# A change to a kernel

A Trainium2 kernel in raw Bass. Each change is traced through the code before it is run; then its result is given, and at the end why.

## The inputs

From the reference program:

~~~python
kernel_name = 'mk_cond_seq_d2_seqx_r8_58cd03'
~~~

The reference program's inputs, by name, type and shape:

~~~text
x: float32 [2, 512, 128]
cond_1024: float32 [2, 128]
L0_cond_ln1_g: float32 [128]
L0_cond_ln1_b: float32 [128]
L0_cond_ln2_g: float32 [128]
L0_cond_ln2_b: float32 [128]
L0_cond_ada_w: float32 [128, 768]
L0_cond_ada_b: float32 [768]
L0_cond_grid_wq: float32 [128, 128]
L0_cond_grid_wk: float32 [128, 128]
L0_cond_grid_wv: float32 [128, 128]
L0_cond_grid_wo: float32 [128, 128]
L0_cond_reg_wq: float32 [128, 128]
L0_cond_reg_wk: float32 [128, 128]
L0_cond_reg_wv: float32 [128, 128]
L0_cond_reg_wo: float32 [128, 128]
L0_cond_ent_wq: float32 [128, 128]
L0_cond_ent_wk: float32 [128, 128]
L0_cond_ent_wv: float32 [128, 128]
L0_cond_ent_wo: float32 [128, 128]
L0_cond_sem_wq: float32 [128, 128]
L0_cond_sem_wk: float32 [128, 128]
L0_cond_sem_wv: float32 [128, 128]
L0_cond_sem_wo: float32 [128, 128]
L0_cond_fus_wg: float32 [512, 4]
L0_cond_fus_bg: float32 [4]
L0_cond_fus_wo: float32 [128, 128]
L0_cond_ffn_w1: float32 [128, 512]
L0_cond_ffn_w2: float32 [512, 128]
L0_cond_ffn_w3: float32 [128, 512]
L1_cond_norm_g: float32 [128]
L1_cond_norm_b: float32 [128]
L1_cond_Wq: float32 [128, 128]
L1_cond_bq: float32 [128]
L1_cond_Wk: float32 [128, 128]
L1_cond_bk: float32 [128]
L1_cond_Wv: float32 [128, 128]
L1_cond_bv: float32 [128]
L1_cond_emb_W: float32 [128, 256]
L1_cond_emb_b: float32 [256]
L1_cond_sn_g: float32 [128]
L1_cond_sn_b: float32 [128]
L1_cond_out_W: float32 [128, 128]
L1_cond_out_b: float32 [128]
~~~

## The kernel

This version passes the check below. Parts that the changes do not touch are left out, as marked.

~~~python
from contextlib import ExitStack
import concourse.bass as bass
from concourse import mybir
F32 = mybir.dt.float32
BF16 = mybir.dt.bfloat16
ALU = mybir.AluOpType
ACT = mybir.ActivationFunctionType
AX = mybir.AxisListType
P = 128
B, S, D = 2, 512, 128
T = B * S
NT = T // P
QT = S // P
H, DH = 16, 8
G = 4
NG = H // G
F = 512
FT = F // P
# ... lines 19 to 41 stand in the diff
            return ctx.enter_context(nc.sbuf_tensor(name, shape, dt))
        def sem(name):
            return ctx.enter_context(nc.semaphore(name))
        qk_dram = [[nc.dram_tensor(f"qk_{t}{s}", [B * NG, G, DH, TERMS, S], BF16).ap() for s in "kq"] for t in "gs"]
        x_sb = sb("x_sb", [P, NT, D])
        pa = sb("pa", [P, A_END])
# ... lines 48 to 55 stand in the diff
        vb = sb("vb", [P, 4, QT, G, VW])
        prod = sb("prod", [P, 5 * NT * D])
        parts_mem = sb("parts", [P, 4, 3, B, S], BF16)
        kv = sb("kv", [P, 5, 2, NT, D])
        ql = sb("ql", [P, 2, NT, D])
        o_sb = sb("o_sb", [P, 2, QT, B * NG + 1, G * DH])
# ... lines 62 to 68 stand in the diff
        bst = sb("bst", [P, NT, 6])
        rstd = sb("rstd", [P, 4, NT])
# ... lines 71 to 77 left out
        ls = sb("ls", [P, 5 * NT * H])
        lsm = sb("lsm", [P, 2, NT * H])
        wop = sb("wop", [P, B, 4, D + 4])
        a_buf = parts_mem[:, :, :, :, :].rearrange("p a b c d -> p (a b c d)")[:, 0:8192].bitcast(F32) \
# ... lines 82 to 85 left out
        pv = prod[:, :].rearrange("p (n t d) -> p n t d", n=5, t=NT)
        o_loc = pv[:, 1:4:2]
        woT_sb = oev[:, :].rearrange("p (i c) -> p i c", i=4)
# ... lines 89 to 95 stand in the diff
        th = kvf[:, 4096:5120].rearrange("p (n s) -> p n s", n=2)
        hv = kvf[:, 5120:6144].rearrange("p (n s) -> p n s", n=2)
# ... lines 98 to 116 left out
        OUT_BANKS = ((0, 1, 7), (2, 3, 4), (0, 1, 6), (0, 1, 7))
        OW = D + 4
        LAST = ((0, 1, 7), (2, 3, 4))
        ps = ctx.enter_context(nc.psum_tensor("ps", [P, 8, 512], F32))
        def bank(i):
            return ps[:, i, :]
        names = """warm_in warmed x0_in x1_in pa_in wqk_in wb_in wo_in wc_in rw_in cst_in grid0_out sem0_out
# ... lines 124 to 129 left out
          var3 rstd3 xh3_ready xT3 nx3 qv_mm k_mm q_max qv_ready q_exp k_max k_exp kt_mm kt_sb ctx_mm ctx_sb qT qT_sb
          yl_mm var4 rstd4 xh4_ready xT4 h4 h4_tanh u4 z_mm o_ready gb_ready""".split()
# ... lines 132 to 138 stand in the diff
                count[0] += 1
                ins.then_inc(s, 1)
                eng.wait_ge(s, count[0])
# ... lines 142 to 145 left out
        def _(sp):
            xs = x.rearrange("b (t p) d -> b p t d", p=P)
            sp.dma_start(x_sb[:, 0:QT, :], xs[0]).then_inc(sm["x0_in"], 16)
            sp.dma_start(pa[:, :], pk_a).then_inc(sm["pa_in"], 16)
            sp.dma_start(x_sb[:, QT:NT, :], xs[1]).then_inc(sm["x1_in"], 16)
            sp.dma_start(wb[:, 0:512], pk_b[:, 0:512]).then_inc(sm["wqk_in"], 16)
# ... lines 152 to 159 stand in the diff
            def parts_out(i):
                b, n = i // 4, i % 4
                ty, side = n // 2, n % 2
                dst = qk_dram[ty][side].rearrange("(b g) h d j q -> b (g h d) j q", b=B)[b]
                runs = ((5, 1, 0), (3, 2, 0), (0, 3, 0)) if side else ((0, 3, 0), (3, 2, 1), (5, 1, 2))
                for k, (j0, c, first) in enumerate(runs):
                    sp.wait_ge(sm[f"part{k + 1}"], i + 1)
                    src = parts_mem[:, n, first:first + (c if side else 1), b, :]
                    sp.dma_start(dst[:, j0:j0 + c, :], src if side else src.broadcast_to([P, c, S])) \
# ... lines 169 to 183 stand in the diff
                    far = P - 1 - edge
                    end = (NT - 1) * (edge > 0)
                    for dst, src in ((kv[to:to + BULK, slot], kv[at:at + BULK, 1]),
                                     (kv[to + BULK:to + P - 1, slot], kv[at + BULK:at + P - 1, 1]),
                                     (kv[edge:edge + 1, slot, :, tile_to:tile_to + NT - 1],
                                      kv[far:far + 1, 1, :, tile_at:tile_at + NT - 1]),
                                     (kv[edge:edge + 1, slot, :, end], kv[edge:edge + 1, 1, :, end])):
# ... lines 191 to 197 stand in the diff
            sp.wait_ge(qk_out[1][0], OUTS)
            load(1, 0)
            for i in range(4, 8):
# ... lines 201 to 221 stand in the diff
                sp.dma_start(dst[:, pair], x_sb[:, 2 * pair:2 * pair + 2, :]).then_inc(sm["out_done"], 16)
            sp.wait_ge(sm["out_done"], 16 * (NT // 2))
        @block.gpsimd
        def _(gp):
            link = chainer(gp, sm["gp_chain"])
            link(gp.memset(mhalf[:, :], -0.5))
            def inv_std(k, eps, t0, t1, var, ready):
                gp.wait_ge(*var)
                link(gp.tensor_scalar(rstd[:, k, t0:t1], mv[:, k, t0:t1, 1], eps, None, ALU.add))
                gp.tensor_tensor(rstd[:, k, t0:t1], rstd[:, k, t0:t1], mhalf[:, t0:t1], ALU.pow).then_inc(ready, 1)
            for b in range(B):
                inv_std(0, 1e-6, QT * b, QT * (b + 1), (sm["var1"], b + 1), sm["rstd1"])
            gp.memset(vb[:, :, :, :, :], 1.0).then_inc(sm["ones_set"], 1)
            gp.wait_ge(sm["nx_ready"], 2)
# ... lines 236 to 249 stand in the diff
                ins = gp.tensor_tensor(pv[:, n], kv[:, n, 0], ql[:, 0 if n < 3 else 1], ALU.mult)
            link(ins)
            pg = prod[:, :].rearrange("p (g d) -> p g d", d=DH)
            link(gp.tensor_tensor(pg[:, :, 0:4], pg[:, :, 0:4], pg[:, :, 4:8], ALU.add))
            link(gp.tensor_tensor(pg[:, :, 0:2], pg[:, :, 0:2], pg[:, :, 2:4], ALU.add))
# ... lines 255 to 284 stand in the diff
            link(gp.tensor_tensor(cgb, cond, rw[:, R_OB:R_OB + P].unsqueeze(1).broadcast_to([P, B, D]), ALU.mult))
            for b in range(B):
                inv_std(1, 1e-6, QT * b, QT * (b + 1), (sm["var2"], b + 1), sm["rstd2"])
            for b in range(B):
                inv_std(2, 1e-5, QT * b, QT * (b + 1), (sm["var3"], b + 1), sm["rstd3"])
                t = slice(QT * b, QT * (b + 1))
                gp.wait_ge(sm["x2_done"], b + 1)
# ... lines 292 to 295 left out
        def max_evac(act, step, par):
            act.wait_ge(sm["mt_ready"], step + 1)
            act.activation(mrow[:, par, :], bank(7)[0:3 * G, 0:S // 2].bitcast(BF16), ACT.Copy).then_inc(sm["mt_evac"], 1)
        @block.scalar
        def _(act):
            link = chainer(act, sm["act_chain"])
            act.sem_inc(sm["st_free"], 2)
# ... lines 303 to 320 left out
            for t in range(NT):
                act.wait_ge(sm["tok_mm"], t + 1)
                bk = bank(2 + t % 4)
# ... lines 324 to 332 left out
            for j in range(NT, 3 * NT):
                act.wait_ge(sm["tok_mm"], j + 1)
                src = bank(2 + j % 4)
                if j < 2 * NT:
                    dst = kv[:, 1:4:2, :, j - NT, :]
                    act.activation(dst, src.rearrange("p (n a d) -> p n a d", n=2, a=2), ACT.Copy).then_inc(sm["tok_act"], 1)
# ... lines 339 to 341 left out
                if j == 15:
                    max_evac(act, 0, 0)
            def o_evac(n):
# ... lines 345 to 377 stand in the diff
                act.activation(nT[:, b, :], bank((5, 0)[b]), ACT.Identity, scale=ga[:, 1, b:b + 1],
# ... lines 379 to 393 left out
            def q_exp(b):
                act.wait_ge(sm["q_max"], b + 1)
                qb = q_sb[:, QT * b:QT * (b + 1), :]
                act.activation(qb, qb, ACT.Exp).then_inc(sm["q_exp"], 1)
# ... lines 398 to 444 left out
        def _(dve):
            link = chainer(dve, sm["dve_chain"])
# ... lines 447 to 461 left out
            dve.tensor_copy(silb[:, :, :], sil[:, 2, :].unsqueeze(2).broadcast_to([P, B, P])).then_inc(sm["silb_ready"], 1)
# ... lines 463 to 475 left out
            dve.tensor_tensor(ba[:, :, :], ba[:, :, :], ada[:, 3:6, :], ALU.add).then_inc(sm["ga_ready"], 1)
# ... lines 477 to 480 left out
            dve.tensor_scalar(gr[:, :, D:2 * D], gr[:, :, D:2 * D], 0.5, None, ALU.mult).then_inc(sm["gr_ready"], 1)
            for i in range(9):
                if i < 8:
# ... lines 484 to 487 left out
                    dve.scalar_tensor_tensor(resid[i % 3], bank(4 + n), SCALE if n % 2 else 1.0, parts_mem[:, n, 0, b, :],
                                             ALU.mult, ALU.subtract).then_inc(sm["resid1"], 1)
                if i >= 1:
                    b, n = (i - 1) // 4, (i - 1) % 4
                    dve.wait_ge(sm["resid1"], i)
# ... lines 493 to 519 stand in the diff
                dve.reciprocal(orec[:, :].unsqueeze(2), t7[:, :, DH:DH + 1]).then_inc(sm["o_rec"], 1)
# ... lines 521 to 527 stand in the diff
                i, n, bk = ((0, 3, 6), (3, 1, 7))[k // 3]
                src = bank(bk)[:, 0:n * (D + 4)].rearrange("p (i c) -> p i c", i=n)
# ... lines 530 to 538 left out
                if k == 5:
                    ins.then_inc(sm["fold_sb"], 1)
                    dve.wait_ge(sm["fold_sb"], 1)
# ... lines 542 to 576 stand in the diff
                dve.wait_ge(sm["p_mm"], 2 * (k + 1))
# ... lines 578 to 586 left out
            def x1_pair(k):
                g = gate[:, k]
                dve.wait_ge(sm["gate_exp"], k + 1)
# ... lines 590 to 592 left out
                for m in range(8):
# ... lines 594 to 597 left out
                    src = bank(OUT_BANKS[k][j])[:, OW * i:OW * i + D] if i < 3 else \
# ... lines 599 to 608 left out
            def xhat(k, b, src, var, inv, ready):
                dve.wait_ge(inv, b + 1)
                dve.wait_ge(var, b + 1)
                for t in range(QT):
                    normalise(k, QT * b + t, xh[:, QT * b + t, :], src[:, t, :]).then_inc(ready, 1)
# ... lines 614 to 619 left out
            def stats2(b):
                dve.wait_ge(sm["x1_step"], 16 * (b + 1))
# ... lines 622 to 634 stand in the diff
                dve.scalar_tensor_tensor(hv[:, n % 2], th[:, n % 2], 1.0, bank(2 + 2 * (n % 2)), ALU.add, ALU.mult) \
# ... lines 636 to 638 left out
                dve.tensor_tensor(u_sb[:, f, b, :], hv[:, n % 2], bank(3 + 2 * (n % 2)), ALU.mult).then_inc(sm["u_ready"], 1)
            def x2(b):
# ... lines 641 to 644 left out
                dve.tensor_tensor(tiles(b), tiles(b), hb, ALU.add).then_inc(sm["x2_done"], 1)
# ... lines 646 to 649 left out
            def k_max(b):
# ... lines 651 to 654 left out
                dve.tensor_tensor(k[:, 2:3], pa[:, C_BK:C_BK + 1], k[:, 1:2], ALU.subtract).then_inc(sm["k_max"], 1)
# ... lines 656 to 748 left out
        def _(pe):
            pe.sem_inc(sm["ot_ready"], 1)
            pe.sem_inc(sm["a_free"], 2)
# ... lines 752 to 778 left out
            def token_product(j, halves=(0, 1)):
                dst = bank(2 + j % 4)
# ... lines 781 to 791 left out
                side, c = (nxb, 512 * (1 + j // NT)) if j < 2 * NT else (nxs, 1280)
# ... lines 793 to 816 left out
            def fold():
                pe.wait_ge(sm["woT_sb"], 1)
                for i in range(4):
                    dst = bank(6 + i // 3)[:, (D + 4) * (i % 3):(D + 4) * (i % 3 + 1)]
                    pe.matmul(dst[:, 0:D], woT_sb[:, i, :], wc[:, W_FWO:W_FWO + D], start=True, stop=True)
# ... lines 822 to 849 stand in the diff
                    ins = pe.matmul(bank(6)[VW * h:VW * (h + 1), q], vb[:, u, kt, h, :],
                                    a_buf[:, kt % 2, h, q], start=kt == 0 and half == 0, stop=kt == QT - 1 and half == 1)
# ... lines 852 to 869 stand in the diff
            pe.wait_ge(sm["gr_ready"], 1)
# ... lines 871 to 877 stand in the diff
                    if step == 0 and r == 7:
# ... lines 879 to 889 stand in the diff
                    pe.wait_ge(sm["loc_out"], 1)
                    pe.wait_ge(sm["s_max"], 16 * STEPS)
                elif t == QT:
                    pe.wait_ge(sm["o_norm"], STEPS + 1)
                elif t not in (1, QT + 1):
                    pe.wait_ge(sm["oT_sb"], t - 1)
                def tile(ty):
                    first = b * NG + 1
                    return o_sb[:, ty, q, first:first + NG, :].rearrange("p g c -> p (g c)")
                srcs = [tile(0), o_loc[:, 0, t, :], o_loc[:, 1, t, :], tile(1)]
                for i, src in enumerate(srcs):
                    ins = pe.transpose(bank((t % 2, 5 + t % 2 * 2)[b])[:, P * i:P * (i + 1)], src, ident)
                ins.then_inc(sm["oT"], 1)
            def out_product(t):
                k, j = t // 2, t % 2
                pe.wait_ge(sm["oT_sb"], (QT, QT, NT, NT)[k])
                if k == 0:
                    pe.wait_ge(sm["o_norm"], STEPS)
                elif k >= 2:
                    pe.wait_ge(sm["x1_step"], 8 if k == 2 else 24)
                    pe.wait_ge(sm["o_evac"], STEPS + 1)
                for i in range(4):
                    bk, c = (OUT_BANKS[k][j], OW * i) if i < 3 else (OUT_BANKS[k][2], OW * j)
# ... lines 913 to 960 stand in the diff
                if n >= 2:
# ... lines 962 to 1017 left out
            def xT2(b):
                pe.wait_ge(sm["oT_sb"], NT)
# ... lines 1020 to 1022 left out
            def xT4(b):
# ... lines 1024 to 1030 stand in the diff
            pe.wait_ge(sm["x1_step"], 8)
            pe.wait_ge(sm["o_evac"], STEPS + 1)
# ... lines 1033 to 1037 left out
            pe.wait_ge(sm["oT_sb"], NT)
# ... lines 1039 to 1087 left out
def _constants():
    import numpy as np
# ... lines 1090 to 1097 stand in the diff
        kside[3 * t + 1] = -s * at
        kside[3 * t + 2] = s
# ... lines 1100 to 1115 stand in the diff
        if t % QT == 0:
# ... lines 1117 to 1124 stand in the diff
    from concourse.bass_utils import run_bass_kernel_spmd as run
# ... lines 1126 to 1132 stand in the diff
    cond = a["cond_1024"]
    cols = np.stack([l0["ln1_g"], l0["ln2_g"], l1["sn_g"], l0["ln1_b"], l0["ln2_b"], l1["sn_b"], l1["norm_g"], l1["norm_b"],
                     l1["bk"], cond[0], cond[1], block(ab, 1), block(ab, 4), block(eb, 0), block(ab, 0), block(ab, 3),
                     block(eb, 1)], 1)
    pk_a = np.concatenate([cols, block(aw, 1), block(aw, 4), block(ew, 0), block(aw, 0), block(aw, 3), block(ew, 1),
                           block(aw, 2), block(aw, 5), eye, hmask, lmask], 1)
    pk_b = np.concatenate([l0["grid_wk"], l0["grid_wq"], l0["sem_wk"], l0["sem_wq"],
# ... lines 1140 to 1142 left out
    w2 = l0["ffn_w2"].reshape(FT, P, D).transpose(1, 0, 2).reshape(P, FT * D)
    pk_c = np.concatenate([l0["grid_wo"], l0["reg_wo"], l0["ent_wo"], l0["sem_wo"], l0["fus_wo"], fwg,
# ... lines 1145 to 1151 stand in the diff
    args.append(nc.dram_tensor("out", (B, S, D), F32, kind="ExternalOutput").ap())
    program(nc, *args)
    r = run(nc, [arrays], core_ids=[0])
    return r.results[0]["out"]
~~~

## The check

Each version is built for the chip and then run in the instruction-level simulator with its race detector on. The run must end, and the outputs must be finite and agree with the reference within bounds. A version can fail by a data race, a semaphore race, a deadlock, NaN or inf, wrong values, a read of memory that it has not written, or a refusal by the build. The simulator fills memory that was never written with NaN and refuses most reads of bytes that still belong to an earlier tile.

## Change 1, to the kernel above

~~~diff
--- before.py
+++ after.py
@@ -19,23 +19,27 @@
 SCALE = 1.0 / DH ** 0.5
 TERMS = 6
 DATA = TERMS * DH
-MROW = 64
+HALF = P // 2
+BIAS = 3 * QT
+MROW = DATA + BIAS
+PARTS = 3
+CROWS = HALF - DATA
 OUTS = 16 * 2 * 3
-LOADS = 16 * (2 + 1)
-ROWS = MROW + 3 * G
+LOADS = 16 * 2 * 2
 STEPS = 2 * B * NG
 VW = 32
 WARM = 20
-LOOPED = STEPS // 4 - 1
 T_AT = (5, 7, 9, 11)
-O_AT = (6, 7)
+O_AT = (10, 11)
 BULK = 112
+HEADS = (1, 0, 3, 2)
+LOC_SOFT = 3
 C_GAIN, C_BIAS, C_NG, C_NB, C_BK, C_COND, C_ADA, C_END = 0, 3, 6, 7, 8, 9, 11, 17
 A_W, A_GW, A_ID, A_HM, A_LM, A_END = (C_END + n for n in (0, 768, 1024, 1152, 1280, 1304))
 R_G, R_BQ, R_BV, R_OB, R_COND, R_FB, R_END = 0, 256, 384, 512, 640, 896, 900
 W_WO, W_FWO, W_FWG, W_W1, W_W3, W_W2, W_QV, W_K, W_OUT, W_END = (
     0, 512, 640, 656, 1168, 1680, 2192, 2448, 2576, 2704)
-def program(nc, x, pk_a, pk_b, pk_c, rows, cst_bf, stk_c, stk_o, out):
+def program(nc, x, pk_a, pk_b, pk_c, rows, cst_bf, stk_c, out):
     ctx = ExitStack()
     with ctx:
         def sb(name, shape, dt=F32):
@@ -48,8 +52,8 @@
         wb = sb("wb", [P, 1536])
         wc = sb("wc", [P, W_END])
         rw = sb("rw", [P, R_END])
-        cb = sb("cb", [P, 2 * P], BF16)
-        stk = sb("stk", [ROWS, 4, 2, G, S], BF16)
+        cb = sb("cb", [P, 6 * P], BF16)
+        stk = sb("stk", [P, 4, 2, G // 2, S], BF16)
         nxb = sb("nx", [P, B, S])
         nxs = sb("nxs", [P, B, S])
         vc = sb("vc", [P, 2, B * NG, QT, G * DH])
@@ -62,7 +66,7 @@
         oev = sb("oev", [P, S])
         mneg = sb("mneg", [P, 2, G * QT])
         mres = sb("mres", [P, 2, G * QT])
-        mprt = sb("mprt", [P, 2, QT, 3, G], BF16)
+        mprt = sb("mprt", [P, 2, QT, G, PARTS], BF16)
         mrow = sb("mrow", [G * 3, 2, S], BF16)
         orec = sb("orec", [P, QT * G])
         mv = sb("mv", [P, 4, NT, 2])
@@ -89,7 +93,11 @@
         ident = pa[:, A_ID:A_ID + P]
         hmask = pa[:, A_HM:A_HM + P]
         lmask = pa[:, A_LM:A_LM + 3 * NT]
-        ident_b, diag_b = cb[:, 0:P], cb[:, P:2 * P]
+        ident_b = cb[:, 0:P]
+        def ident_h(half, f):
+            return cb[HALF * half:HALF * (half + 1), P * (2 + f):P * (3 + f)]
+        def diag_h(half, f):
+            return cb[HALF * half:HALF * (half + 1), P * (4 + f):P * (5 + f)]
         oT_sb = kvf[:, 0:2048].rearrange("p (n i c) -> p n i c", n=QT, i=4)
         xh = kvf[:, 2048:3072].rearrange("p (t d) -> p t d", t=NT)
         nT = kvf[:, 3072:4096].rearrange("p (b s) -> p b s", b=B)
@@ -132,7 +140,7 @@
         sm = {n: sem(n) for n in names}
         load_done = [sem(f"load_done{u}") for u in range(4)]
         v_done = [sem(f"v_done{u}") for u in range(4)]
-        m_done = [sem(f"m_done{u}") for u in range(4)]
+        m_done = [[sem(f"m_done{u}_{p}") for p in range(2)] for u in range(4)]
         def chainer(eng, s):
             count = [0]
             def link(ins):
@@ -152,8 +160,8 @@
             sp.dma_start(rw[:, :], rows).then_inc(sm["rw_in"], 16)
             sp.dma_start(wb[:, 512:1536], pk_b[:, 512:1536]).then_inc(sm["wb_in"], 16)
             stk_r = stk[:, :, :, :, :].rearrange("r a b c d -> r (a b c d)")
-            sp.dma_start(stk_r[DATA:MROW, :], stk_c).then_inc(sm["cst_in"], 16)
-            sp.dma_start(stk_r[MROW:ROWS, :], stk_o).then_inc(sm["cst_in"], 16)
+            for half in range(2):
+                sp.dma_start(stk_r[HALF * half + DATA:HALF * (half + 1), :], stk_c).then_inc(sm["cst_in"], 16)
             sp.dma_start(cb[:, :], cst_bf).then_inc(sm["cst_in"], 16)
             sp.dma_start(wc[:, 0:W_W1], pk_c[:, 0:W_W1]).then_inc(sm["wo_in"], 16)
             sp.dma_start(wc[:, W_W1:W_END], pk_c[:, W_W1:W_END]).then_inc(sm["wc_in"], 16)
@@ -169,15 +177,17 @@
                         .then_inc(qk_out[ty][b], 16)
             def load(u, bg):
                 for side in range(2):
-                    src = qk_dram[u % 2][side].rearrange("n h d j q -> n (d j) h q")
-                    sp.dma_start(stk[0:DATA, u, side, :, :], src[bass.ds(bg, 1)].rearrange("o r h q -> (o r) h q")) \
-                        .then_inc(load_done[u], 16)
-                sp.dma_start(stk[MROW:ROWS, u, 1, :, :].rearrange("r h q -> r (h q)"), stk_o[:, G * S:2 * G * S]) \
-                    .then_inc(load_done[u], 16)
-            def max_rows(step, u):
+                    src = qk_dram[u % 2][side].rearrange("n (p s) d j q -> n s (d j) p q", s=2)
+                    for half in range(2):
+                        sp.dma_start(stk[HALF * half:HALF * half + DATA, u, side, :, :], src[bg, half]) \
+                            .then_inc(load_done[u], 16)
+            def max_rows(step):
+                u = step % 4
                 sp.wait_ge(sm["mt_evac"], step + 1)
-                sp.dma_start(stk[MROW:ROWS, u, 1, :, :],
-                             mrow[:, u % 2, :].unsqueeze(1).broadcast_to([3 * G, G, S])).then_inc(m_done[u], 16)
+                for h in HEADS:
+                    at = HALF * (h % 2) + MROW
+                    sp.dma_start(stk[at:at + PARTS, u, 1, h // 2, :],
+                                 mrow[PARTS * h:PARTS * (h + 1), u % 2, :]).then_inc(m_done[u][h // 2], 16)
             def neighbours():
                 sp.wait_ge(sm["tok_act"], 3 * NT)
                 for slot, to, at, edge, tile_to, tile_at in ((0, 1, 0, 0, 1, 0), (2, 0, 1, P - 1, 0, 1)):
@@ -191,7 +201,6 @@
                         sp.dma_start(dst, src).then_inc(sm["kv_moved"], 16)
             for i in range(3):
                 parts_out(i)
-            sp.wait_ge(sm["cst_in"], 48)
             sp.wait_ge(qk_out[0][0], OUTS)
             load(0, 0)
             parts_out(3)
@@ -201,21 +210,16 @@
                 parts_out(i)
             for u in range(2, 4):
                 load(u, 1)
-            max_rows(0, 0)
+            max_rows(0)
             neighbours()
             for ty in range(2):
                 sp.wait_ge(qk_out[ty][1], OUTS)
-            def steps(it, last):
-                for u in range(4):
-                    n = 4 * it + u
-                    if not (last and u == 3):
-                        max_rows(n + 1, (u + 1) % 4)
-                    if not last:
-                        sp.wait_ge(sm["a_free"], 2 + 4 * (n + 1))
-                        load(u, 2 * (it + 1) + u // 2)
-            with sp.Fori(0, LOOPED) as it:
-                steps(it, False)
-            steps(LOOPED, True)
+            for n in range(STEPS):
+                if n + 1 < STEPS:
+                    max_rows(n + 1)
+                if n + 4 < STEPS:
+                    sp.wait_ge(sm["a_free"], 2 + 4 * (n + 1))
+                    load(n % 4, (n + 4) // 2)
             for pair in range(NT // 2):
                 sp.wait_ge(sm["o_ready"], pair + 1)
                 dst = out.rearrange("b (n t p) d -> p (b n) t d", n=2, p=P)
@@ -236,14 +240,30 @@
             for par in range(2):
                 gp.tensor_copy(nxs[:, :, par::2], nxb[:, :, 1 - par::2]).then_inc(sm["nxs_ready"], 1)
             l5 = ls[:, :].rearrange("p (n c) -> p n c", n=5)
-            def spread_v(u, bg):
-                gp.tensor_copy(vb[:, u, :, :, 0:DH].rearrange("p k h (o c) -> p o k h c", o=1),
-                               vc[:, u % 2, bass.ds(bg, 1)].rearrange("p o k (h c) -> p o k h c", h=G)) \
-                    .then_inc(v_done[u], 1)
+            def spread_v(n):
+                u, bg = n % 4, n // 2
+                gp.tensor_copy(vb[:, u, :, :, 0:DH].rearrange("p k h c -> p k h c"),
+                               vc[:, u % 2, bg].rearrange("p k (h c) -> p k h c", h=G)).then_inc(v_done[u], 1)
+            def split(step):
+                par = step % 2
+                m = mneg[:, par, :].rearrange("p (q h) -> p q h", h=G)
+                r = mres[:, par, :].rearrange("p (q h) -> p q h", h=G)
+                gp.wait_ge(sm["s_max"], 16 * (step + 1))
+                if step >= 2:
+                    gp.wait_ge(sm["mt_ready"], step - 1)
+                gp.tensor_copy(mprt[:, par, :, :, 0], m).then_inc(sm["split_step"], 1)
+                gp.wait_ge(sm["split_step"], 3 * step + 1)
+                gp.tensor_tensor(r, m, mprt[:, par, :, :, 0], ALU.subtract).then_inc(sm["split_step"], 1)
+                gp.wait_ge(sm["split_step"], 3 * step + 2)
+                gp.tensor_copy(mprt[:, par, :, :, 1], r).then_inc(sm["split_step"], 1)
+                gp.wait_ge(sm["split_step"], 3 * step + 3)
+                gp.tensor_tensor(mprt[:, par, :, :, 2], r, mprt[:, par, :, :, 1], ALU.subtract).then_inc(sm["m_split"], 1)
             gp.wait_ge(sm["ones_set"], 1)
             gp.wait_ge(sm["tok_act"], 2 * NT)
-            for u in range(4):
-                spread_v(u, u // 2)
+            for n in range(4):
+                spread_v(n)
+            split(0)
+            split(1)
             gp.wait_ge(sm["tok_act"], 4 * NT)
             gp.wait_ge(sm["kv_moved"], 16 * 8)
             for n in range(5):
@@ -255,30 +275,43 @@
             link(gp.tensor_tensor(ls[:, :].unsqueeze(2), pg[:, :, 0:1], pg[:, :, 1:2], ALU.add))
             lr = ls[:, 0:3 * NT * H].rearrange("p (n h) -> p n h", h=H)
             gp.tensor_tensor(lr, lr, lmask.unsqueeze(2).broadcast_to([P, 3 * NT, H]), ALU.add).then_inc(sm["loc_scores"], 1)
-            with gp.Fori(0, LOOPED) as it:
-                for u in range(4):
-                    gp.wait_ge(sm["a_free"], 2 + 4 * (4 * it + u + 1))
-                    spread_v(u, 2 * (it + 1) + u // 2)
-            gp.wait_ge(sm["loc_max"], 1)
-            gp.tensor_tensor(l5[:, 0:3, :], l5[:, 0:3, :], lsm[:, 0:1, :].broadcast_to([P, 3, NT * H]), ALU.subtract)
-            gp.tensor_tensor(l5[:, 3:5, :], l5[:, 3:5, :], lsm[:, 1:2, :].broadcast_to([P, 2, NT * H]), ALU.subtract) \
-                .then_inc(sm["loc_soft"], 1)
-            gp.wait_ge(sm["loc_exp"], 1)
-            link(gp.tensor_tensor(lsm[:, :, :], l5[:, 0:4:3, :], l5[:, 1:5:3, :], ALU.add))
-            gp.tensor_tensor(lsm[:, 0, :], lsm[:, 0, :], l5[:, 2, :], ALU.add).then_inc(sm["loc_sum"], 1)
-            for n in range(5):
+            def local_weights(n):
                 w = ls[:, n * NT * H:(n + 1) * NT * H].unsqueeze(2).broadcast_to([P, NT * H, DH])
-                ins = gp.tensor_tensor(pv[:, n].rearrange("p t (h d) -> p (t h) d", d=DH),
-                                       kv[:, n, 1].rearrange("p t (h d) -> p (t h) d", d=DH), w, ALU.mult)
-            link(ins)
-            link(gp.tensor_tensor(pv[:, 0], pv[:, 0], pv[:, 1], ALU.add))
-            gp.tensor_tensor(o_loc[:, 0], pv[:, 0], pv[:, 2], ALU.add)
-            link(gp.tensor_tensor(o_loc[:, 1], pv[:, 3], pv[:, 4], ALU.add))
-            gp.wait_ge(sm["loc_inv"], 4)
-            for a in range(2):
-                o8 = o_loc[:, a].rearrange("p t (h d) -> p (t h) d", d=DH)
-                ins = gp.tensor_tensor(o8, o8, lsm[:, a, :].unsqueeze(2).broadcast_to([P, NT * H, DH]), ALU.mult)
-            ins.then_inc(sm["loc_out"], 1)
+                link(gp.tensor_tensor(pv[:, n].rearrange("p t (h d) -> p (t h) d", d=DH),
+                                      kv[:, n, 1].rearrange("p t (h d) -> p (t h) d", d=DH), w, ALU.mult))
+            def local_part(n):
+                if n == LOC_SOFT:
+                    gp.wait_ge(sm["loc_max"], 1)
+                    gp.tensor_tensor(l5[:, 0:3, :], l5[:, 0:3, :], lsm[:, 0:1, :].broadcast_to([P, 3, NT * H]), ALU.subtract)
+                    gp.tensor_tensor(l5[:, 3:5, :], l5[:, 3:5, :], lsm[:, 1:2, :].broadcast_to([P, 2, NT * H]),
+                                     ALU.subtract).then_inc(sm["loc_soft"], 1)
+                elif n == LOC_SOFT + 2:
+                    gp.wait_ge(sm["loc_exp"], 1)
+                    link(gp.tensor_tensor(lsm[:, :, :], l5[:, 0:4:3, :], l5[:, 1:5:3, :], ALU.add))
+                    gp.tensor_tensor(lsm[:, 0, :], lsm[:, 0, :], l5[:, 2, :], ALU.add).then_inc(sm["loc_sum"], 1)
+                    local_weights(0)
+                elif n == LOC_SOFT + 3:
+                    local_weights(1)
+                    local_weights(2)
+                elif n == LOC_SOFT + 4:
+                    local_weights(3)
+                    local_weights(4)
+                elif n == LOC_SOFT + 5:
+                    link(gp.tensor_tensor(pv[:, 0], pv[:, 0], pv[:, 1], ALU.add))
+                    gp.tensor_tensor(o_loc[:, 0], pv[:, 0], pv[:, 2], ALU.add)
+                    link(gp.tensor_tensor(o_loc[:, 1], pv[:, 3], pv[:, 4], ALU.add))
+                elif n == LOC_SOFT + 6:
+                    gp.wait_ge(sm["loc_inv"], 1)
+                    for a in range(2):
+                        o8 = o_loc[:, a].rearrange("p t (h d) -> p (t h) d", d=DH)
+                        ins = gp.tensor_tensor(o8, o8, lsm[:, a, :].unsqueeze(2).broadcast_to([P, NT * H, DH]), ALU.mult)
+                    ins.then_inc(sm["loc_out"], 1)
+            for n in range(STEPS - 2):
+                if n + 4 < STEPS:
+                    gp.wait_ge(sm["a_free"], 2 + 4 * (n + 1))
+                    spread_v(n + 4)
+                split(n + 2)
+                local_part(n)
             gp.wait_ge(sm["rw_in"], 16)
             cond = rw[:, R_COND:R_COND + 256].rearrange("p (b d) -> p b d", b=B)
             gp.tensor_scalar(cgh, cond, 0.5, None, ALU.mult)
@@ -345,33 +378,30 @@
                 act.wait_ge(sm["a_free"], 4 * n + 2)
                 act.wait_ge(sm["ot_ready"], n + 1)
                 act.activation(oev[:, :], bank(6), ACT.Copy).then_inc(sm["o_evac"], 1)
-            def steps(it, last):
-                for u in range(4):
-                    n = 4 * it + u
-                    for kt in range(QT):
-                        act.wait_ge(sm["a_free"], 4 * n + kt + 1)
-                        for p in range(2):
-                            act.wait_ge(sm["st_ready"], 8 * n + 2 * kt + p + 1)
-                            act.activation(a_buf[:, kt % 2, 2 * p:2 * p + 2, :], ps[:, 2 + 2 * p:4 + 2 * p, :], ACT.Exp) \
-                                .then_inc(sm["st_free"], 1)
-                            if kt == 0 and p == 1:
-                                o_evac(n)
-                            if kt == 2 and p == 1 and not (last and u == 3):
-                                max_evac(act, n + 1, (u + 1) % 2)
-                        if last and u == 0 and kt == 1:
-                            act.wait_ge(sm["loc_soft"], 1)
-                            act.activation(ls[:, :], ls[:, :], ACT.Exp).then_inc(sm["loc_exp"], 1)
-                        if last and u == 3 and kt == 2:
-                            gate_exp(0)
+            def step(n):
+                for kt in range(QT):
+                    act.wait_ge(sm["a_free"], 4 * n + kt + 1)
+                    for p in range(2):
+                        act.wait_ge(sm["st_ready"], 8 * n + 2 * kt + p + 1)
+                        act.activation(a_buf[:, kt % 2, 2 * p:2 * p + 2, :], ps[:, 2 + 2 * p:4 + 2 * p, :], ACT.Exp) \
+                            .then_inc(sm["st_free"], 1)
+                        if kt == 0 and p == 1:
+                            o_evac(n)
+                        if kt == 1 and p == 0 and n + 1 < STEPS:
+                            max_evac(act, n + 1, (n + 1) % 2)
+                    if n == LOC_SOFT + 1 and kt == 0:
+                        act.wait_ge(sm["loc_soft"], 1)
+                        act.activation(ls[:, :], ls[:, :], ACT.Exp).then_inc(sm["loc_exp"], 1)
+                    if n == STEPS - 1 and kt == 3:
+                        gate_exp(0)
             def gate_exp(k):
                 act.wait_ge(sm["logits"], k + 1)
                 act.activation(gate[:, k], gate[:, k], ACT.Exp).then_inc(sm["gate_exp"], 1)
             act.wait_ge(sm["grid1_out"], OUTS)
             act.wait_ge(sm["sem1_out"], OUTS)
             act.wait_ge(sm["primed"], 1)
-            with act.Fori(0, LOOPED) as it:
-                steps(it, False)
-            steps(LOOPED, True)
+            for n in range(STEPS):
+                step(n)
             o_evac(STEPS)
             def nx2(b):
                 act.wait_ge(sm["xT2"], b + 1)
@@ -493,27 +523,12 @@
                     dve.wait_ge(sm["part2"], i)
                     dve.tensor_tensor(parts_mem[:, n, 2, b, :], resid[(i - 1) % 3], parts_mem[:, n, 1, b, :], ALU.subtract) \
                         .then_inc(sm["part3"], 1)
-            def row_max(step, r, par):
+            def row_max(step, r):
+                if r == 0 and step >= 2:
+                    dve.wait_ge(sm["m_split"], step - 1)
                 dve.wait_ge(sm["s_ready"], 16 * step + r + 1)
-                dve.tensor_reduce(mneg[:, par, r:r + 1], bank(r % 2), AX.X, ALU.max, negate=True) \
+                dve.tensor_reduce(mneg[:, step % 2, r:r + 1], bank(r % 2), AX.X, ALU.max, negate=True) \
                     .then_inc(sm["s_max"], 1)
-            def split(step, par, k):
-                m = mneg[:, par, :].rearrange("p (h q) -> p q h", h=G)
-                r = mres[:, par, :].rearrange("p (h q) -> p q h", h=G)
-                if k == 0:
-                    dve.wait_ge(sm["s_max"], 16 * (step + 1))
-                else:
-                    dve.wait_ge(sm["split_step"], 4 * step + k)
-                if k == 0:
-                    dve.tensor_copy(mprt[:, par, :, 0, :], m).then_inc(sm["split_step"], 1)
-                elif k == 1:
-                    dve.tensor_tensor(r, m, mprt[:, par, :, 0, :], ALU.subtract).then_inc(sm["split_step"], 1)
-                elif k == 2:
-                    dve.tensor_copy(mprt[:, par, :, 1, :], r).then_inc(sm["split_step"], 1)
-                elif k == 3:
-                    dve.tensor_tensor(r, r, mprt[:, par, :, 1, :], ALU.subtract).then_inc(sm["split_step"], 1)
-                else:
-                    dve.tensor_copy(mprt[:, par, :, 2, :], r).then_inc(sm["m_split"], 1)
             def o_inv(n):
                 t7 = bank(7).rearrange("p (n c) -> p n c", c=VW)
                 dve.wait_ge(sm["ot_ready"], n + 2)
@@ -521,7 +536,7 @@
             def o_norm(n, ty, slot):
                 t4d = bank(7).rearrange("p (q h c) -> p q h c", q=QT, c=VW)
                 dve.wait_ge(sm["o_rec"], n + 1)
-                dst = o_sb[:, ty, :, bass.ds(slot, 1), :].rearrange("p q o (h d) -> p q (o h) d", d=DH)
+                dst = o_sb[:, ty, :, slot, :].rearrange("p q (h d) -> p q h d", d=DH)
                 inv = orec[:, :].rearrange("p (q h) -> p q h", q=QT).unsqueeze(3).broadcast_to([P, QT, G, DH])
                 dve.tensor_tensor(dst, t4d[:, :, :, 0:DH], inv, ALU.mult).then_inc(sm["o_norm"], 1)
             def fold(k):
@@ -542,35 +557,30 @@
                     dve.memset(bank(6), 1.0).then_inc(sm["primed"], 1)
             for step in range(2):
                 for r in range(4 * G):
-                    row_max(step, r, step)
-                    if step == 1 and r < 5:
-                        split(0, 0, r)
+                    row_max(step, r)
                     if step == 0 and 8 <= r < 14:
                         fold(r - 8)
-            def steps(it, last):
-                for u in range(4):
-                    n = 4 * it + u
-                    ahead = not (last and u >= 2)
-                    for kt in range(QT):
-                        for r in range(4 * kt, 4 * kt + 4):
-                            if ahead:
-                                row_max(n + 2, r, u % 2)
-                            if r < 5 and not (last and u == 3):
-                                split(n + 1, (u + 1) % 2, r)
-                            if r == 4:
-                                o_inv(n)
-                            if r == 5:
-                                o_norm(n, (u + 1) % 2, 2 * it + (u + 1) // 2)
-                            if last and u == 2 and r in T_AT:
-                                t = T_AT.index(r)
-                                dve.wait_ge(sm["oT"], t + 1)
-                                dve.tensor_copy(oT_sb[:, t], bank(t % 2).rearrange("p (i c) -> p i c", i=4)) \
-                                    .then_inc(sm["oT_sb"], 1)
-                            if last and (u, r) in ((0, 11), (0, 15), (1, 3), (1, 7)):
-                                c = NT * H // 4 * (2 * u + (r % 8 == 7 or r == 15))
-                                dve.wait_ge(sm["loc_sum"], 1)
-                                dve.reciprocal(lsm[:, :, c:c + NT * H // 4], lsm[:, :, c:c + NT * H // 4]) \
-                                    .then_inc(sm["loc_inv"], 1)
+            def step_max(n):
+                ahead = n + 2 < STEPS
+                for r in range(4 * G):
+                    if ahead:
+                        row_max(n + 2, r)
+                    if r == 8:
+                        o_inv(n)
+                    if r == 9:
+                        o_norm(n, (n + 1) % 2, (n + 1) // 2)
+                    if n == LOC_SOFT and r == 3:
+                        dve.wait_ge(sm["loc_scores"], 1)
+                        link(dve.tensor_tensor(lsm[:, :, :], l5[:, 0:4:3, :], l5[:, 1:5:3, :], ALU.max))
+                        dve.tensor_tensor(lsm[:, 0, :], lsm[:, 0, :], l5[:, 2, :], ALU.max).then_inc(sm["loc_max"], 1)
+                    if n == LOC_SOFT + 4 and r == 3:
+                        dve.wait_ge(sm["loc_sum"], 1)
+                        dve.reciprocal(lsm[:, :, :], lsm[:, :, :]).then_inc(sm["loc_inv"], 1)
+                    if n == STEPS - 2 and r in T_AT:
+                        t = T_AT.index(r)
+                        dve.wait_ge(sm["oT"], t + 1)
+                        dve.tensor_copy(oT_sb[:, t], bank(t % 2).rearrange("p (i c) -> p i c", i=4)) \
+                            .then_inc(sm["oT_sb"], 1)
             def gate_logits(k):
                 g, g3 = gate[:, k], gate_3[:, k]
                 b0, _, b3 = OUT_BANKS[k]
@@ -622,13 +632,9 @@
                 norm_stats(1, b, tiles(b), sm["var2"], done=2)
             def xh2(b):
                 xhat(1, b, tiles(b), sm["var2"], sm["rstd2"], sm["xh2_ready"])
-            with dve.Fori(0, LOOPED) as it:
-                steps(it, False)
             l5 = ls[:, :].rearrange("p (n c) -> p n c", n=5)
-            dve.wait_ge(sm["loc_scores"], 1)
-            link(dve.tensor_tensor(lsm[:, :, :], l5[:, 0:4:3, :], l5[:, 1:5:3, :], ALU.max))
-            dve.tensor_tensor(lsm[:, 0, :], lsm[:, 0, :], l5[:, 2, :], ALU.max).then_inc(sm["loc_max"], 1)
-            steps(LOOPED, True)
+            for n in range(STEPS):
+                step_max(n)
             def ffn(b, f):
                 n = FT * b + f
                 dve.wait_ge(sm["h_tanh"], n + 1)
@@ -822,28 +828,45 @@
                     ins = pe.matmul(dst[:, D:D + 4], woT_sb[:, i, :], wc[:, W_FWG + 4 * i:W_FWG + 4 * (i + 1)],
                                     start=True, stop=True)
                 ins.then_inc(sm["fold_mm"], 1)
-            def score(u, r, step):
-                h, q = r // QT, r % QT
+            def score(step, r):
+                u, half, q, pair = step % 4, r % 2, r // G, r % G // 2
+                at = HALF * half
                 dst = bank(r % 2)
-                if step is not None:
+                if 16 * step + r >= 2:
                     pe.wait_ge(sm["s_max"], 16 * step + r - 1)
-                ins = pe.matmul(dst, stk[:, u, 1, h, P * q:P * (q + 1)], stk[:, u, 0, h, :], start=True, stop=u % 2 == 1)
-                if u % 2 == 0:
-                    ins = pe.matmul(dst[:, P * q:P * (q + 1)], ident_b, diag_b, start=False, stop=True)
-                ins.then_inc(sm["s_ready"], 1)
-            def score_t(u, kt, h, step):
-                if h % 2 == 0:
-                    pe.wait_ge(sm["st_free"], 8 * step + 2 * kt + h // 2 + 1)
-                dst = bank(2 + h)
-                ins = pe.matmul(dst, stk[:, u, 0, h, P * kt:P * (kt + 1)], stk[:, u, 1, h, :], start=True, stop=u % 2 == 1)
-                if u % 2 == 0:
-                    ins = pe.matmul(dst[:, P * kt:P * (kt + 1)], ident_b, diag_b, start=False, stop=True)
-                if h % 2 == 1:
+                ins = pe.matmul(dst, stk[at:at + MROW, u, 1, pair, P * q:P * (q + 1)], stk[at:at + MROW, u, 0, pair, :],
+                                start=True, stop=u % 2 == 1)
+                if u % 2 == 1:
+                    ins.then_inc(sm["s_ready"], 1)
+            def score_diag(step, r, f):
+                half, q = r % 2, r // G
+                if step % 2 == 0:
+                    ins = pe.matmul(bank(r % 2)[:, P * q:P * (q + 1)], ident_h(half, f), diag_h(half, f),
+                                    start=False, stop=f == 1)
+                    if f == 1:
+                        ins.then_inc(sm["s_ready"], 1)
+            def score_t(step, kt, h):
+                u, half, pair = step % 4, h % 2, h // 2
+                at = HALF * half
+                if half == 1:
+                    pe.wait_ge(sm["st_free"], 8 * step + 2 * kt + pair + 1)
+                ins = pe.matmul(bank(2 + h), stk[at:at + MROW + PARTS, u, 0, pair, P * kt:P * (kt + 1)],
+                                stk[at:at + MROW + PARTS, u, 1, pair, :], start=True, stop=u % 2 == 1)
+                if u % 2 == 1 and half == 0:
                     ins.then_inc(sm["st_ready"], 1)
-            def weighted(u, kt, step, half):
+            def score_t_diag(step, kt, h, f):
+                half = h % 2
+                if step % 2 == 0:
+                    ins = pe.matmul(bank(2 + h)[:, P * kt:P * (kt + 1)], ident_h(half, f), diag_h(half, f),
+                                    start=False, stop=f == 1)
+                    if half == 0 and f == 1:
+                        ins.then_inc(sm["st_ready"], 1)
+            def weighted(step, kt, half):
+                u = step % 4
                 if half == 0:
                     pe.wait_ge(sm["st_free"], 2 + 8 * step + 2 * kt + 2)
                     if kt == 0:
+                        pe.wait_ge(v_done[u], step // 4 + 1)
                         pe.wait_ge(sm["o_evac"], step + 1)
                 q = slice(S // 2 * half, S // 2 * (half + 1))
                 for h in range(G):
@@ -852,18 +875,20 @@
                 if half == 1:
                     ins.then_inc(sm["a_free"], 1)
             def o_back(n):
-                pe.wait_ge(sm["mt_evac"], n + 1)
+                pe.wait_ge(sm["mt_evac"], min(n + 2, STEPS))
                 pe.wait_ge(sm["o_evac"], n + 1)
                 for q in range(QT):
                     ins = pe.transpose(bank(7)[:, P * q:P * (q + 1)], oev[:, P * q:P * (q + 1)], ident)
                 ins.then_inc(sm["ot_ready"], 1)
-            def max_t(step, par, normed):
+            def max_t(step):
                 pe.wait_ge(sm["m_split"], step + 1)
-                if normed is not None:
-                    pe.wait_ge(sm["o_norm"], normed)
+                if step >= 2:
+                    pe.wait_ge(sm["o_norm"], step - 1)
+                elif step == 1:
+                    pe.wait_ge(sm["mt_evac"], 1)
                 for q in range(QT):
-                    ins = pe.transpose(bank(7)[0:3 * G, P // 2 * q:P // 2 * (q + 1)].bitcast(BF16),
-                                       mprt[:, par, q].rearrange("p c h -> p (c h)"), ident_b)
+                    ins = pe.transpose(bank(7)[0:PARTS * G, HALF * q:HALF * (q + 1)].bitcast(BF16),
+                                       mprt[:, step % 2, q].rearrange("p h c -> p (h c)"), ident_b)
                 ins.then_inc(sm["mt_ready"], 1)
             pe.wait_ge(sm["cst_in"], 48)
             pe.wait_ge(sm["nxs_ready"], 2)
@@ -871,7 +896,9 @@
             for step in range(2):
                 pe.wait_ge(load_done[step], LOADS)
                 for r in range(4 * G):
-                    score(step, r, step if 16 * step + r >= 2 else None)
+                    score(step, r)
+                    for f in range(2):
+                        score_diag(step, r, f)
                     token_unit(16 * step + r)
                     if step == 0 and r == 3:
                         wo_transposes()
@@ -879,11 +906,14 @@
                         fold()
                     if step == 1 and r == 8:
                         pe.wait_ge(sm["fold_sb"], 1)
-                        max_t(0, 0, None)
-            pe.wait_ge(m_done[0], 16)
+                        max_t(0)
             pe.wait_ge(sm["tok_act"], 4 * NT)
-            for h in range(G):
-                score_t(0, 0, h, 0)
+            for h in HEADS:
+                if h % 2 == 1:
+                    pe.wait_ge(m_done[0][h // 2], 32)
+                score_t(0, 0, h)
+                for f in range(2):
+                    score_t_diag(0, 0, h, f)
             def out_t(t):
                 b, q = t // QT, t % QT
                 if t == 0:
@@ -913,48 +943,43 @@
                     ins = pe.matmul(bank(bk)[:, c:c + OW], oT_sb[:, t % QT, i, :], wop[:, t // QT, i, :],
                                     start=True, stop=True)
                 ins.then_inc(sm["p_mm"], 1)
-            def steps(it, last):
-                for u in range(4):
-                    n = 4 * it + u
-                    ahead = not (last and u >= 2)
-                    w = (u + 2) % 4
-                    for kt in range(QT):
-                        if kt == 0 and ahead:
-                            pe.wait_ge(load_done[w], LOADS * (it + 1 + (u >= 2)))
-                        more = not (last and u == 3 and kt == 3)
-                        if kt == 3 and more:
-                            pe.wait_ge(m_done[(u + 1) % 4], 16 * (it + 1 + (u == 3)))
-                        def st(h):
-                            if more and kt < 3:
-                                score_t(u, kt + 1, h, n)
-                            elif more:
-                                score_t((u + 1) % 4, 0, h, n + 1)
-                        def s(i):
-                            if ahead:
-                                score(w, 4 * kt + i, n + 2)
-                            elif u == 2 and 4 * kt + i in T_AT:
-                                out_t(T_AT.index(4 * kt + i))
-                            elif u == 3 and 4 * kt + i in O_AT:
-                                out_product(O_AT.index(4 * kt + i))
-                        s(0)
-                        st(0)
-                        st(1)
-                        s(1)
-                        if kt == 0:
-                            pe.wait_ge(v_done[u], it + 1)
-                        weighted(u, kt, n, 0)
-                        s(2)
-                        st(2)
-                        st(3)
-                        s(3)
-                        if kt == 1 and not (last and u == 3):
-                            max_t(n + 1, (u + 1) % 2, n + 1)
-                        weighted(u, kt, n, 1)
-                        if kt == 0:
-                            o_back(n)
-            with pe.Fori(0, LOOPED) as it:
-                steps(it, False)
-            steps(LOOPED, True)
+            def score_pair(n, kt, j):
+                s, t = (n + 2, 4 * kt + j), (n, kt + 1, HEADS[j])
+                if kt == QT - 1:
+                    t = (n + 1, 0, HEADS[j])
+                    if n + 1 < STEPS and j % 2 == 0:
+                        pe.wait_ge(m_done[(n + 1) % 4][j // 2], 32 * ((n + 1) // 4 + 1))
+                ahead, more = n + 2 < STEPS, t[0] < STEPS
+                if ahead:
+                    score(*s)
+                if more:
+                    score_t(*t)
+                for f in range(2):
+                    if ahead:
+                        score_diag(*s, f)
+                    if more:
+                        score_t_diag(*t, f)
+                r = 4 * kt + j
+                if n == STEPS - 2 and r in T_AT:
+                    out_t(T_AT.index(r))
+                elif n == STEPS - 1 and r in O_AT:
+                    out_product(O_AT.index(r))
+            def step(n):
+                for kt in range(QT):
+                    if kt == 0 and n + 2 < STEPS:
+                        pe.wait_ge(load_done[(n + 2) % 4], LOADS * ((n + 2) // 4 + 1))
+                    score_pair(n, kt, 0)
+                    score_pair(n, kt, 1)
+                    weighted(n, kt, 0)
+                    score_pair(n, kt, 2)
+                    score_pair(n, kt, 3)
+                    weighted(n, kt, 1)
+                    if kt == 0 and n + 1 < STEPS:
+                        max_t(n + 1)
+                    if kt == 1:
+                        o_back(n)
+            for n in range(STEPS):
+                step(n)
             def h_products(b, f):
                 n = FT * b + f
                 pe.wait_ge(sm["nx2"], b + 1)
@@ -1024,7 +1049,7 @@
                 transposes(LAST[b][0], xh, sm["xT4"], sm["xh4_ready"], QT * b)
             def keep_warm(bk, n):
                 for _ in range(n):
-                    pe.matmul(bank(bk)[:, 0:2 * P], ident_b, cb[:, :], start=True, stop=True)
+                    pe.matmul(bank(bk)[:, 0:2 * P], ident_b, cb[:, 0:2 * P], start=True, stop=True)
             pe.wait_ge(sm["wc_in"], 16)
             for t in range(2, QT):
                 out_product(t)
@@ -1090,8 +1115,8 @@
     bf = mybir.dt.np(BF16)
     tok = np.arange(S)
     tile, at = tok // P, tok % P
-    kside = np.zeros((MROW - DATA, S), np.float32)
-    qside = np.zeros((MROW - DATA, S), np.float32)
+    kside = np.zeros((BIAS, S), np.float32)
+    qside = np.zeros((BIAS, S), np.float32)
     for t in range(QT):
         s = np.sign(tile - t).astype(np.float32)
         kside[3 * t] = -s * P * (tile - t)
@@ -1100,16 +1125,16 @@
         qside[3 * t] = tile == t
         qside[3 * t + 1] = tile == t
         qside[3 * t + 2] = (tile == t) * at
-    stk_c = np.zeros((MROW - DATA, 4, 2, G, S), np.float32)
+    stk_c = np.zeros((CROWS, 4, 2, G // 2, S), np.float32)
     for u in (0, 2):
-        stk_c[:, u, 0] = kside[:, None, :]
-        stk_c[:, u, 1] = qside[:, None, :]
-    stk_o = np.zeros((3, G, 4, 2, G, S), np.float32)
-    for h in range(G):
-        stk_o[:, h, :, 0, h] = 1.0
+        stk_c[:BIAS, u, 0] = kside[:, None, :]
+        stk_c[:BIAS, u, 1] = qside[:, None, :]
+    stk_c[BIAS:BIAS + PARTS, :, 0] = 1.0
     i = np.arange(P)
     diag = -np.abs(i[:, None] - i[None, :]).astype(np.float32)
-    cst_bf = np.concatenate([np.eye(P, dtype=np.float32), diag], 1)
+    eye = np.eye(P, dtype=np.float32)
+    halves = [np.concatenate([m[HALF * f:HALF * (f + 1)]] * 2, 0) for m in (eye, diag) for f in range(2)]
+    cst_bf = np.concatenate([eye, diag] + halves, 1)
     hmask = (i[:, None] // DH == i[None, :] // DH).astype(np.float32)
     lmask = np.zeros((P, 3, NT), np.float32)
     for t in range(NT):
@@ -1117,8 +1142,7 @@
             lmask[0, 0, t] = -1e9
         if t % QT == QT - 1:
             lmask[P - 1, 2, t] = -1e9
-    return (np.eye(P, dtype=np.float32), hmask, lmask.reshape(P, 3 * NT), cst_bf.astype(bf),
-            stk_c.reshape(MROW - DATA, -1).astype(bf), stk_o.reshape(3 * G, -1).astype(bf))
+    return eye, hmask, lmask.reshape(P, 3 * NT), cst_bf.astype(bf), stk_c.reshape(CROWS, -1).astype(bf)
 def kernel(**inputs):
     import numpy as np
     import concourse.bacc as bacc
@@ -1126,7 +1150,7 @@
     a = {k: np.asarray(v) for k, v in inputs.items()}
     l0 = {k[8:]: v for k, v in a.items() if k.startswith("L0_cond_")}
     l1 = {k[8:]: v for k, v in a.items() if k.startswith("L1_cond_")}
-    eye, hmask, lmask, cst_bf, stk_c, stk_o = _constants()
+    eye, hmask, lmask, cst_bf, stk_c = _constants()
     def block(w, j):
         return w[..., P * j:P * (j + 1)]
     aw, ab, ew, eb = l0["ada_w"], l0["ada_b"], l1["emb_W"], l1["emb_b"]
@@ -1145,7 +1169,7 @@
                            l0["ffn_w1"], l0["ffn_w3"], w2, l1["Wq"], l1["Wv"], l1["Wk"], l1["out_W"]], 1)
     row = np.concatenate([block(ab, 2), block(ab, 5), l1["bq"], l1["bv"], l1["out_b"], cond[0], cond[1], l0["fus_bg"]])
     arrays = {"x": a["x"], "pk_a": pk_a, "pk_b": pk_b, "pk_c": pk_c, "rows": np.broadcast_to(row, (P, R_END)),
-              "cst_bf": cst_bf, "stk_c": stk_c, "stk_o": stk_o}
+              "cst_bf": cst_bf, "stk_c": stk_c}
     arrays = {k: np.ascontiguousarray(v) for k, v in arrays.items()}
     nc = bacc.Bacc("TRN2", target_bir_lowering=False, num_devices=1)
     args = [nc.dram_tensor(k, v.shape, mybir.dt.from_np(v.dtype), kind="ExternalInput").ap() for k, v in arrays.items()]
~~~

### Trace

1. Hunks in order.
- Constants: `MROW` = 60, `PARTS` = 3, `CROWS` = 16, `LOADS` = 64, `O_AT` = (10, 11), `HEADS` = (1, 0, 3, 2).
- Buffers: `cb` has 6·128 columns, `stk` is two 64-partition halves with two heads each, `mprt` becomes q, h, c.
- `ident_h`/`diag_h`; `m_done` becomes 4×2 semaphores.
- SP: new `stk_c` loads, `load`, `max_rows`; the `cst_in` wait goes; the loop is unrolled.
- Pool: `split` arrives from DVE; local attention is spread by `local_part`.
- ACT: `max_evac` moves to kt 1, p 0; `gate_exp(0)` to kt 3; `loc_exp` to step 4.
- DVE: `row_max` order, `o_inv`/`o_norm` at r 8/9, loc work at steps 3 and 7.
- PE: row-tiled scores, split diagonals, `max_t` at kt 0, `o_back` at kt 1.
- Host constants.

2. Row layout. Half s of `stk` holds data in rows 64s to 64s+47, `stk_c` in rows +48 to +63. Host rows 0..11 are the bias, rows 12..14 are ones on side 0, the last is zero. `score` reads 60 rows and excludes the max; `score_t` reads 63, so rows 60..62 multiply ones by the three max parts. The load's "(p s)" gives head 2p+s, and `score` uses half = r%2, pair = r%4//2, so head r%4. `mneg` column r = 4q+h is viewed as "(q h)". All agree. Every read row is written, odd-u bias rows with zeros.

3. Does the removed SP wait on `cst_in` leave the constants' DMA racing `max_rows` on rows 60..62? `max_rows(0)` waits `mt_evac` 1, which needs `max_t(0)`, after `pe.wait_ge(sm["cst_in"], 48)`. Two halves plus `cst_bf` make exactly 48. The loads touch rows 0..47 only. Closed.

4. The diagonal. `cst_bf` blocks 2,3 are eye halves, 4,5 diag halves, each stacked twice. Summing f = 0,1 gives eye-transposed times diag, the whole diagonal. The score has `start=True` on a bank; both diagonals use `start=False` there, with no other start in that bank between. The Trainium skill's PSUM page says different row tiles must not write one bank at once. Score bank r%2 equals the half; `score_t` bank 2+h always uses half h%2; the diagonals use the same half. Each bank has one row tile within these groups. Stationary and moving operands both start at 0 or both at 64.

5. Signals within a pair. `HEADS` issues half 1 first, which waits `st_free`; half 0 then increments `st_ready`. For even steps the increment is on half 0's f = 1 diagonal, issued after half 1's f = 1. The skill's TensorE page says matmuls complete in program order, so both banks are ready. Values: (0,0) waits 1 and 2, met by the initial 2; (n+1,0,pair) waits 8n+9+pair, exactly the count after `Exp` of (n,3,pair). `score` r waits `s_max` 16·step+r−1, freeing the bank used two ranks earlier.

6. Loads and max rows. A load gives 2·2·16 = 64 = `LOADS`. PE at n=0 waits slot 2 for 64; n=2 waits slot 0 for 128, loaded after `a_free` 6; n=13 waits slot 3 for 256. All `score_t(n)` precede the last `weighted(n)`, so the overwrite is ordered. Each `m_done[u][p]` gets two DMAs, 32; waits are 32, and 32·((n+1)//4+1) at j = 0 and 2. Step 4 awaits 64, step 15 awaits 128. `mrow` order (h c) matches `PARTS * h`. Could `max_evac(n+2)` overwrite `mrow` under the DMA of step n? PE waited both pair semaphores before step n's scores, and `max_t(n+2)` comes in step n+1: ordered.

7. Pool `split`. Three increments of `split_step` per step; waits 3·step+1, +2, +3 separate every dependent pair. Reads of `mneg` wait `s_max` 16(step+1); DVE's next use of that parity waits `m_split` step−1, the completion of `split(step-2)`. `mprt` reuse waits `mt_ready` step−1, that is `max_t(step-2)`. No PSUM operand is involved, so the PSUM rule does not bar Pool.

8. Bank 7 in a middle trip, n=5: `max_t(6)` waits `o_norm` 5 (n=4 evacuated); ACT evacuates to `mt_evac` 7; `o_back(5)` waits min(7,16); DVE `o_inv(5)` waits `ot_ready` 7, the initial 1 plus six backs; `o_norm(5)` makes 6; `max_t(7)` waits 6. At n=15 no `max_t` runs and `o_back` waits 16, reached in step 14. n=0: `max_t(1)` waits `mt_evac` 1. Every handoff is ordered.

9. Can Pool starve PE? `max_t(n+1)` needs `split(n+1)`. For n=0 that is `split(1)`, before Pool's loop, needing only startup scores. For n≥1 it is Pool trip n−1, after scores issued in step n−1 and, in trips where `n + 4 < STEPS` holds, after `a_free` of step n−1. `max_t(0)` needs `split(0)` after `tok_act` 16; that wait preceded the moved split in Pool's code, while the full evacuation mapping is left out. The neighbour work waits `kv_moved`, issued after `max_rows(0)`; `split(0)` and `split(1)` precede it. No cycle appears.

10. Local attention. `loc_scores` precedes DVE step 3 r 3; Pool trip 3 uses `loc_max`; ACT waits `loc_soft` in step 4. Pool's `split(5)` precedes that part and needs scores already issued in step 3. Trip 5 takes `loc_exp` and gives `loc_sum`; DVE step 7 inverts; trip 9 waits `loc_inv` 1, one full reciprocal. Linked multiplies order the `pv` sums. `o_loc[:, 0]` is unlinked, but the following sum is linked in each core's queue before the next part. `out_t(0)` in step 14 waits `loc_out`.

11. The tail. At step 14 `out_t` runs at r 5, 7, 9, 11; DVE copies at the same ranks, with `o_inv(14)` at r 8 after `o_back(14)` at the end of kt 1. PE reaches r 9 afterwards with `oT_sb` 1. At step 15 `out_product` at r 10 waits `o_norm` 16, DVE r 9 after `o_back(15)` at kt 1; bank 7 is then free. `gate_exp(0)` follows the kt 3 exponentials, so PE's last `weighted` is not blocked by it. DVE's post-loop order is left out; `gate_exp(0)` still precedes `o_evac(STEPS)` as before.

12. Space: `cb` grows 1,024 bytes per partition, `stk` shrinks from 32 to 16 KiB. V spreading still follows `a_free`, and `weighted` waits `v_done` n//4+1.

13. Forecast: no fault is found. The riskiest new access is the row-tiled accumulation beside bank 7's reordered sharing; the half-to-bank mapping and `pe.wait_ge(sm["mt_evac"], min(n + 2, STEPS))` with `o_norm` step−1 close it. The version should pass.

Verdict before the run: it passes the check (chance of passing: 83 in 100).

### Result

The version failed with a data race.

~~~text
PsumBankConflict: PSUM bank conflict (core 0): PE WRITE(ps) and the earlier DVE READ(ps) both use PSUM bank 7, partitions 0-31, and nothing orders them: the earlier instruction is DVE instruction #348 and engine PE is only synchronized with DVE instructions through #346.
Prior Instruction I-1831 : DVE TensorTensor wait:S[o_rec]>=15 out=[dt.float32@o_sb_set+1376:[[2304, 128], [288, 4], [1, 32]]] in=[dt.float32@ps_set+3584:[[4096, 128], [32, 16], [1, 8]], dt.float32@orec_set:[[16, 128], [1, 16], [0, 8]]] op=AluOpType.mult  update:S[o_norm]++1
Current Instruction I-4581 :  PE Matmult wait:S[o_evac]>=16 out=[dt.float32@ps_set+3584:[[4096, 128], [1, 128]]] in=[dt.float32@pa_set+1041:[[1321, 128], [1, 128]], dt.float32@oev_set:[[512, 128], [1, 128]]] start_tensor_calc=True stop_tensor_calc=True is_transpose=True tile_size=(128, 128) tile_position=(0, 0) 
~~~

## Trying a fix

PE's transpose into bank 7, waiting `o_evac` 16, is `o_back(15)`. DVE instruction #348, waiting `o_rec` 15, is the multiply of `o_norm(14)`, which reads bank 7 and then makes `o_norm` 15. Change 1 put `max_t(n + 1)` at kt 0, before `o_back(n)` at kt 1, so its wait for `o_norm` n guards both writers. The condition `n + 1 < STEPS` drops that call at n = 15. `mt_evac` and `o_evac` at 16 count ACT's work, and the last `max_t(15)` asked only for `o_norm` 14. Step 8 of the trace checked `mt_evac` there and missed DVE's read. The repair must supply `o_norm` 15 before the last transposes. `o_back` is the place, since only it writes the bank there; earlier trips keep the wait in `max_t`.

~~~diff
--- before.py
+++ after.py
@@ -877,4 +877,6 @@
             def o_back(n):
                 pe.wait_ge(sm["mt_evac"], min(n + 2, STEPS))
+                if n == STEPS - 1:
+                    pe.wait_ge(sm["o_norm"], n)
                 pe.wait_ge(sm["o_evac"], n + 1)
                 for q in range(QT):
~~~

The fifteenth `o_norm` increment completes DVE's read, so the transposes now follow it. DVE reaches `o_norm(14)` at rank 9 of step 14 after `o_back(14)`, and needs nothing from PE's step 15, so no cycle arises. The next increment needs `o_back(15)`, so it follows the wait. Later bank 7 writes in `out_product` wait for `o_norm` 16. The left-out tail could hide another fault, but its printed handoffs look ordered. Chance of passing: 88 in 100.

The patched version passed the check.

The run confirms that `o_norm` 15 before `o_back(15)` cures the race, and that the printed handoffs after it hold in the simulator; the patched version was not run on a chip. The added wait is taken only in the last step; it holds the last transposes, and what follows them in PE's queue, until DVE's read is done. The try's "since only it writes the bank there" is false: `out_product(0)` writes bank 7 in step 15 too, after its own wait for `o_norm` 16.

## Why change 1 failed

The rule is the one on the Trainium skill's PSUM page: a TensorE write and a VectorE read must not overlap on one bank and quadrant, so a wait has to order them. On a chip an overlap raises `PSUM_COLLISION` and mostly gives the reader wrong data; how often the two would overlap there was not measured.

Before the change, `max_t(n + 1, (u + 1) % 2, n + 1)` followed `o_back(n)`. In step 14 it waited for `o_norm` 15, ahead of `o_back(15)`.

The trace in hindsight. Step 8 went wrong. It ran n = 5, then wrote "At n=15 no `max_t` runs and `o_back` waits 16, reached in step 14" and concluded "Every handoff is ordered". A wait already met was taken for one that orders a later DVE read. The printed `step_max` puts that read at r 9 of step 14. PE's last wait on DVE before `o_back(15)` in the printed lines is `oT_sb` 2 in `out_t(3)`, which the copies at r 5 and r 7 meet.

Step 11 looked at `out_product` after `o_back(15)` but not at `o_back(15)` against `o_norm(14)`. Step 13 then named `min(n + 2, STEPS)` with `o_norm` step−1 as the closing lines, although these are where the order fails in the last trip.

To carry over. When a reordering makes one bank's reuse depend on a wait carried by the next step's work, follow the chain in the last trip, where that work is absent: a clamped count such as `min(n + 2, STEPS)` is already met and orders nothing new.
